# A change to a kernel

A Trainium2 kernel in raw Bass for eight cores. Each change is traced through the code before it is run; then its result is given, and at the end why.

## The inputs

From the reference program:

~~~python
kernel_name = 'mk_prb_d1_jaxref_2048_acd927'
def setup_inputs(seed: int = 0):
    np.random.seed(seed)
    _w = jnp.asarray
    def _L0_attn_setup():
        import jax, jax.numpy as jnp
        import numpy as np
        B, T, C = (2, 2048, 2048)
        H, KVH = (8, 2)
        DH = C // H
        ROPE_BASE = 10000.0
        NEG = -1000000000.0
        def _rope_tables(t, d):
            inv = 1.0 / ROPE_BASE ** (jnp.arange(0, d, 2, dtype=jnp.float32) / d)
            f = jnp.arange(t, dtype=jnp.float32)[:, None] * inv[None, :]
            cos = jnp.concatenate([jnp.cos(f), jnp.cos(f)], axis=-1)
            sin = jnp.concatenate([jnp.sin(f), jnp.sin(f)], axis=-1)
            return (cos, sin)
        def _apply_rope(x, cos, sin):
            d = x.shape[-1] // 2
            x1, x2 = (x[..., :d], x[..., d:])
            rot = jnp.concatenate([-x2, x1], axis=-1)
            return x * cos + rot * sin
        def _head_dirs():
            trig = np.array([[sx, sy, sz] for sx in (1.0, -1.0) for sy in (1.0, -1.0) for sz in (1.0, -1.0)], dtype=np.float32)
            return jnp.asarray(trig / np.sqrt(3.0))
        key = jax.random.key(seed)
        ks = jax.random.split(key, 6)
        s = 0.02
        return {'x': jax.random.normal(ks[0], (B, T, C), jnp.float32), 'Wq': jax.random.normal(ks[1], (C, H * DH), jnp.float32) * s, 'Wk': jax.random.normal(ks[2], (C, KVH * DH), jnp.float32) * s, 'Wv': jax.random.normal(ks[3], (C, KVH * DH), jnp.float32) * s, 'Wo': jax.random.normal(ks[4], (C, C), jnp.float32) * s, 'head_scales': jax.random.normal(ks[5], (H,), jnp.float32) * 0.1}
    _L0_attn_in = _L0_attn_setup()
    def _L0_ffn_setup():
        import jax, jax.numpy as jnp
        import numpy as np
        EPS = 1e-08
        def ternary_quantize(w):
            threshold = 0.7 * jnp.mean(jnp.abs(w), axis=-1, keepdims=True)
            q = jnp.where(w > threshold, 1.0, jnp.where(w < -threshold, -1.0, 0.0)).astype(w.dtype)
            return w + jax.lax.stop_gradient(q - w)
        key = jax.random.key(seed)
        k1, k2, k3 = jax.random.split(key, 3)
        B, S, D_in, D_out = (4, 2048, 2048, 2048)
        x = jax.random.normal(k1, (B, S, D_in), dtype=jnp.float32)
        bound = np.sqrt(6.0 / D_in)
        weight = jax.random.uniform(k2, (D_out, D_in), dtype=jnp.float32, minval=-bound, maxval=bound)
        bias = jax.random.normal(k3, (D_out,), dtype=jnp.float32) * 0.01
        return {'x': x, 'weight': weight, 'bias': bias}
    _L0_ffn_in = _L0_ffn_setup()
    _d = {
        "L0_attn_x": _L0_attn_in["x"],
        "L0_attn_Wq": _L0_attn_in["Wq"],
        "L0_attn_Wk": _L0_attn_in["Wk"],
        "L0_attn_Wv": _L0_attn_in["Wv"],
        "L0_attn_Wo": _L0_attn_in["Wo"],
        "L0_attn_head_scales": _L0_attn_in["head_scales"],
        "L0_ffn_weight": _L0_ffn_in["weight"],
        "L0_ffn_bias": _L0_ffn_in["bias"],
    }
    _x0 = _d["L0_attn_x"]
    _d["L0_attn_x"] = jax.random.normal(jax.random.fold_in(jax.random.key(seed), 1), (8, 2048, 2048), dtype=_x0.dtype)
    del _x0
    return _d
~~~

## The kernel

This version passes the check below. Parts that the changes do not touch are left out, as marked.

~~~python
import numpy as np
import ml_dtypes
import concourse.bass as bass
import concourse.mybir as mybir
from contextlib import ExitStack
from concourse.bass_utils import run_bass_kernel_spmd
F32 = mybir.dt.float32
BF16 = mybir.dt.bfloat16
AF = mybir.ActivationFunctionType
ALU = mybir.AluOpType
AX = mybir.AxisListType
bfd = ml_dtypes.bfloat16
B, T, C = 8, 2048, 2048
H, KVH, DH = 8, 2, 256
NT = T // 128
NCH = C // 128
NEG = -1.0e9
# ... lines 18 to 31 stand in the diff
    tb = trig.astype(bfd).astype(np.float32)
    dirs = np.zeros((128, 24), dtype=np.float32)
# ... lines 34 to 43 left out
_CONSTS = host_constants()
_CACHED = {}
def unit(u):
    h, qt = u // NT, u % NT
    return h, qt, qt // 4, qt % 4
def s_banks(u):
    _, qt, g, j = unit(u)
# ... lines 51 to 57 left out
JOBS = []
A_BANKS = 6
def _job(key, who):
    JOBS.append((key, who))
# ... lines 62 to 69 left out
for _tb in range(3):
    for _half in range(2):
        _job(("Q", 0, _tb, _half), "a")
# ... lines 73 to 115 stand in the diff
        _job(("OV", _h, _g, 0), "a")
        _job(("OV", _h, _g, 1), "a")
# ... lines 118 to 121 left out
JOB = {key: n for n, (key, _) in enumerate(JOBS)}
BANK = [n % A_BANKS if n < N_A else 4 + n % 4 for n in range(len(JOBS))]
# ... lines 124 to 129 left out
F_LIST = [key for key, _ in JOBS if key[0] == "F"]
F_NO = {key: k for k, key in enumerate(F_LIST)}
QP_NO = {key: k for k, key in enumerate(key for key, _ in JOBS if key[0] == "QP")}
# ... lines 133 to 140 stand in the diff
for _key, _who in TURNS:
    _c[_who] += 1
    TURNED.append((_who, _c[_who]))
ROPES = [("k", tb, kv) for tb in range(4) for kv in range(2)] + [("q", 0, tb) for tb in range(3)]
# ... lines 145 to 151 stand in the diff
        return JOB[("K", key[1], 2 * key[2])], JOB[("K", key[1], 2 * key[2] + 1)]
    return JOB[("Q", key[1], key[2], 0)], JOB[("Q", key[1], key[2], 1)]
def build_program():
    nc = bass.Bass("TRN2", target_bir_lowering=False)
    ap = {}
    def inp(name, shape, dt):
        ap[name] = nc.dram_tensor(name, shape, dt, kind="ExternalInput").ap()
# ... lines 159 to 162 left out
    inp("WV", [C, KVH * DH], F32)
    inp("WO", [C, C], F32)
# ... lines 165 to 178 stand in the diff
    with ExitStack() as ctx:
# ... lines 180 to 184 left out
        def new(name, cols, dt):
            size = cols * (4 if dt == F32 else 2)
            place[name] = top[0]
            top[0] += (size + 31) // 32 * 32
            assert top[0] <= nc.sbuf_usable_end, name
            return nc.alloc_sbuf_tensor_at(name, [128, cols], dt, offset=place[name])
        def over(name, cols, dt, where, shift=0):
            return nc.alloc_sbuf_tensor_at(name, [128, cols], dt, offset=place[where] + shift)
# ... lines 193 to 196 left out
        def sem(name):
            return ec(nc.semaphore(name))
# ... lines 199 to 209 stand in the diff
        eg = [new(f"eg{k}", T, BF16) for k in range(2)]
        pt = new("pt", NCH * 512, BF16)
        ptb = new("ptb", 12 * 512, BF16)
# ... lines 213 to 220 stand in the diff
        maskG = new("maskG_sb", 128, F32)
        hs = new("hs_sb", H, F32)
        hs2 = new("hs2", 2 * H, F32)
# ... lines 224 to 230 stand in the diff
        tqb = new("tqb", 4, F32)
        cm = new("cm", 2 * NT * H, F32)
        sums = [new(f"sums{k}", 8, F32) for k in range(2)]
# ... lines 234 to 254 stand in the diff
        def jbank(b):
            return ps_s[:, b * 512:(b + 1) * 512] if b < 4 else (ps_j + ps_t)[b - 4][:, :]
        def tbank(n):
            return ps_t[n % 2][:, :].bitcast(BF16)
        d_const = sem("d_const")
# ... lines 260 to 271 stand in the diff
        d_ao = [sem(f"d_ao{k}") for k in range(2)]
        d_aoT = [sem(f"d_aoT{k}") for k in range(H)]
        d_wo = [sem(f"d_wo{k}") for k in range(4)]
        d_yb = [sem(f"d_yb{k}") for k in range(NYB)]
        d_out = [sem(f"d_out{k}") for k in range(NYB)]
        p_turn = sem("p_turn")
        p_job = sem("p_job")
        p_s = sem("p_s")
        p_o = sem("p_o")
        a_turn = sem("a_turn")
        a_job = sem("a_job")
        a_sqrt = sem("a_sqrt")
        a_norm = sem("a_norm")
        a_abs = sem("a_abs")
# ... lines 286 to 288 left out
        v_job = sem("v_job")
        v_hs = sem("v_hs")
        v_st = sem("v_st")
        v_rp = sem("v_rp")
        v_cm = sem("v_cm")
        v_q = sem("v_q")
# ... lines 295 to 302 left out
        def copied(e, n):
            who, value = COPIED[n]
            e.wait_ge(a_job if who == "a" else v_job, value)
        def turned(e, n):
            who, value = TURNED[n]
            e.wait_ge(a_turn if who == "a" else v_turn, value)
# ... lines 309 to 321 stand in the diff
                    sp.wait_ge(d_y[k % 3], 16 * (k // 3))
# ... lines 323 to 357 stand in the diff
                if j == 0 and u >= 8:
                    _, _, g2, _ = unit(u - 8)
                    sp.wait_ge(p_job, JOB[("OV", unit(u - 8)[0], g2, 1)] + 1)
# ... lines 361 to 372 stand in the diff
                    else:
                        sp.wait_ge(v_cm, 2)
# ... lines 375 to 394 stand in the diff
                sp.wait_ge(d_pt[k], 16 * (NU // 4))
            for n in range(64):
                o, tb = n // 4, n % 4
                if n >= NYB:
                    sp.wait_ge(d_out[n % NYB], 16 * (n // NYB))
# ... lines 400 to 405 left out
        def _(gp):
# ... lines 407 to 410 left out
            for q in range(4):
                gp.dma_start(out=wk[:, q * 2048:(q + 1) * 2048].rearrange("p (c n) -> p c n", c=4),
                             in_=ap["WK"][q * 512:(q + 1) * 512, :].rearrange("(c p) n -> p c n", p=128)
# ... lines 414 to 439 stand in the diff
                if s >= 6 and (s - 6) % 4 == 0 and s - 3 < NU:
                    h, _, g, _ = unit(s - 3)
                    for half in range(2):
# ... lines 443 to 464 stand in the diff
                gp.dma_start(out=ap["OUTT"][o * 128:(o + 1) * 128, tb * 512:(tb + 1) * 512],
                             in_=yb[n % NYB][:]).then_inc(d_out[n % NYB], 16)
        @block.tensor
        def _(pe):
# ... lines 469 to 474 left out
            def turn(key, src, lo, cnt):
                n = TURN[key]
                if n >= 2:
                    turned(pe, n - 2)
                bank = tbank(n)
                for b in range(cnt):
                    m = pe.transpose(bank[:, b * 128:(b + 1) * 128],
                                     src[:, lo + b * 128:lo + (b + 1) * 128], ident[:])
                m.then_inc(p_turn, 1)
# ... lines 484 to 494 left out
            def by_block(key, weight, c0, c1, ready):
                n = JOB[key]
                tb = key[2] if key[0] != "K" else key[1]
                if c0 == 0:
                    ready()
                    open_job(n)
                o = jbank(BANK[n])
                for c in range(c0, c1):
                    x = (tb * NCH + c) * 512
                    m = pe.matmul(o, weight(c), xnT[:, x:x + 512], start=c == 0, stop=c == NCH - 1)
                if c1 == NCH:
                    m.then_inc(p_job, 1)
            def k_job(tb, mth):
                by_block(("K", tb, mth), lambda c: wk[:, c * 512 + mth * 128:c * 512 + mth * 128 + 128],
# ... lines 509 to 525 stand in the diff
                pe.wait_ge(v_rp, 4 * ROPE[("q", h, tb)] + 4)
                o = open_job(n)
                for j in range(4):
# ... lines 529 to 535 stand in the diff
                    for half in range(2):
# ... lines 537 to 541 left out
                            k_job(tt // 4 - 1, mth)
# ... lines 543 to 551 stand in the diff
            pe.wait_ge(v_cm, 2)
            o = open_job(JOB[("CM",)])
            for i, src in enumerate((cmx, cmn)):
                for qt in range(NT):
                    lo = (i * NT + qt) * H
                    m = pe.matmul(o[:, lo:lo + H], src[0:H, qt * 128:(qt + 1) * 128], ident[0:H, 0:H],
                                  start=True, stop=True)
# ... lines 559 to 571 stand in the diff
                if u == 0:
# ... lines 573 to 576 left out
                if j == 0:
                    pe.wait_ge(v_rp, 4 * ROPE[("q", h, g)] + 4)
                b0 = s_banks(u)[0] * 512
                q0 = qT[:, qt * 128:(qt + 1) * 128]
                q1 = qT[:, T + qt * 128:T + (qt + 1) * 128]
# ... lines 582 to 588 stand in the diff
                pe.matmul(ps_s[:, lo:lo + 128], ident[:], maskS[:], start=False, stop=True).then_inc(p_s, 1)
            def weigh(h, g, half):
# ... lines 591 to 594 left out
                o = open_job(n)
# ... lines 596 to 602 stand in the diff
            for s in range(NSLOT):
# ... lines 604 to 615 left out
            def obank(n):
                k = n % 8
# ... lines 618 to 624 stand in the diff
                    m.then_inc(p_o, 1)
            pe.wait_ge(a_es, NU)
# ... lines 627 to 634 left out
            for o in range(2, NT):
# ... lines 636 to 642 left out
                else:
                    for tb in range(4):
                        pe.wait_ge(v_o, 4 * (o - 2) + tb + 1)
                        for c in range(NCH):
# ... lines 647 to 653 stand in the diff
            def turn_x(tt):
                n = TURN[("x", tt, 1)]
                ve.wait_ge(p_turn, n + 1)
                dst = xnT[:].rearrange("p (tb c t) -> p tb c t", tb=4, c=NCH)
                lo = (tt % 4) * 128
                ve.tensor_copy(dst[:, tt // 4, 8:16, lo:lo + 128],
                               tbank(n).rearrange("p (c t) -> p c t", c=8)).then_inc(v_turn, 1)
            def rope(key):
                r = ROPE[key]
# ... lines 663 to 672 stand in the diff
                copied(ve, nA)
                copied(ve, nB)
                if key[0] == "q" and key[1] >= 1:
# ... lines 676 to 692 stand in the diff
                    v0 = 5 * tt
                    ve.wait_ge(d_xt[tt % 3], 16 * (tt // 3 + 1))
                    if tt >= 2:
                        ve.wait_ge(a_norm, tt - 1)
# ... lines 697 to 712 left out
                    v_copy(tt - 2)
# ... lines 714 to 731 stand in the diff
                k = QP_NO[key]
                o = jbank(BANK[n])
                cols = slice(h * NT + 4 * tb, h * NT + 4 * tb + 4)
                cmv = cm[:].rearrange("p (i q h) -> p i q h", i=2, h=H)
                ve.wait_ge(p_job, n + 1)
                if k >= 1:
                    ve.wait_ge(v_qp, 3 * k)
                ve.tensor_copy(qp[:, cols], o[:, 0:4]).then_inc(v_qp, 1)
                ve.scalar_tensor_tensor(tqa[:], o[:, 0:4], -1.0, cmv[:, 0, 4 * tb:4 * tb + 4, h],
                                        ALU.mult, ALU.mult).then_inc(v_qp, 1)
                ve.scalar_tensor_tensor(tqb[:], o[:, 0:4], -1.0, cmv[:, 1, 4 * tb:4 * tb + 4, h],
                                        ALU.mult, ALU.mult).then_inc(v_job, 1)
                copied(ve, n)
                ve.tensor_tensor(nmg[:, cols], tqa[:], tqb[:], ALU.min).then_inc(v_qp, 1)
            def f_copy(key):
                _, o, tb = key
                n = JOB[key]
                k = F_NO[key]
                ve.wait_ge(d_x[k % 3], 16 * (k // 3 + 1))
                ve.wait_ge(p_job, n + 1)
                ve.scalar_tensor_tensor(xy[k % 3][:], jbank(BANK[n]), bias[:, o:o + 1], xy[k % 3][:],
                                        ALU.add, ALU.add).then_inc(v_job, 1)
            copied(ve, JOB[("KP", 3)])
            ve.tensor_tensor_scan(cmx[0:H, :], kprow[0:H, :], kprow[0:H, :], -3.0e38, ALU.max, ALU.max
                                  ).then_inc(v_cm, 1)
# ... lines 757 to 763 stand in the diff
            ve.wait_ge(p_job, n + 1)
            ve.tensor_copy(cm[:], jbank(BANK[n])[:, 0:2 * NT * H]).then_inc(v_job, 1)
# ... lines 766 to 777 stand in the diff
                    ve.wait_ge(d_kpb[h % 2], 16 * (h // 2 + 1))
                if j == 0:
                    ve.wait_ge(v_qp, 3 * QP_NO[("QP", h, g)] + 3)
                if u >= 2:
                    ve.wait_ge(a_eg, u - 1)
                ve.scalar_tensor_tensor(gd[u % 2][:], kpb[h % 2][:, qt * 128:(qt + 1) * 128],
                                        qp[:, u:u + 1], maskG[:], ALU.mult, ALU.add).then_inc(v_gd, 1)
            diagonal(0)
# ... lines 786 to 791 stand in the diff
                    sm, e, g_ = sums[u % 2], es[u % 3], eg[u % 2]
# ... lines 793 to 808 left out
                if join:
# ... lines 810 to 819 stand in the diff
                    ve.tensor_scalar(e[:, 0:kl], e[:, 0:kl], sm[:, 6:7], None, ALU.mult).then_inc(v_sc, 1)
                    ve.wait_ge(v_sc, 2 * u + 2)
# ... lines 822 to 827 stand in the diff
# ... lines 828 to 831 left out
        def _(ac):
# ... lines 833 to 863 left out
            for tb in range(4):
                n = JOB[("KP", tb)]
# ... lines 866 to 901 stand in the diff
                ac.wait_ge(p_job, n + 1)
# ... lines 903 to 912 stand in the diff
                    kl = (qt + 1) * 128
                    if s >= 2:
                        ac.wait_ge(v_pc, s - 1)
                    ac.wait_ge(v_gd, s + 1)
# ... lines 917 to 926 left out
                if s < NU:
# ... lines 928 to 931 left out
                    ac.activation(es[s % 3][:, 0:kl], ps_s[:, b0:b0 + kl], AF.Exp, bias=nmx[s % 2][:],
                                  accum_out=sm[:, 0:1]).then_inc(a_es, 1)
                if s >= 6 and (s - 6) % 4 == 0 and s - 3 < NU:
# ... lines 935 to 940 stand in the diff
    x = np.ascontiguousarray(np.asarray(L0_attn_x, dtype=np.float32))
    wq = np.ascontiguousarray(np.asarray(L0_attn_Wq, dtype=np.float32))
    wk = np.ascontiguousarray(np.asarray(L0_attn_Wk, dtype=np.float32))
    wv = np.ascontiguousarray(np.asarray(L0_attn_Wv, dtype=np.float32))
    wo = np.ascontiguousarray(np.asarray(L0_attn_Wo, dtype=np.float32))
    hs = np.asarray(L0_attn_head_scales, dtype=np.float32)
    wf = np.ascontiguousarray(np.asarray(L0_ffn_weight, dtype=np.float32))
    bias = np.ascontiguousarray(np.asarray(L0_ffn_bias, dtype=np.float32).reshape(NCH, 128).T)
# ... lines 949 to 955 stand in the diff
# ... lines 956 to 970 left out
~~~

## The check

Each version is built for the chip and then run in the instruction-level simulator with its race detector on. The run must end, and the outputs must be finite and agree with the reference within bounds. A version can fail by a data race, a semaphore race, a deadlock, NaN or inf, wrong values, a read of memory that it has not written, or a refusal by the build. The simulator fills memory that was never written with NaN and refuses most reads of bytes that still belong to an earlier tile.

## Change 1, to the kernel above

~~~diff
--- before.py
+++ after.py
@@ -18,14 +18,13 @@
 SCALE = 1.0 / 16.0
 NU = H * NT
 NSLOT = NU + 3
-EARLY = 4
 def host_constants():
     d = {}
     inv = 1.0 / (10000.0 ** (np.arange(0, DH, 2, dtype=np.float64) / DH))
     t = np.arange(T, dtype=np.float64)
     f = t[:, None] * inv[None, :]
-    d["cosT"] = np.cos(f).T.astype(bfd).copy()
-    d["sinT"] = np.sin(f).T.astype(bfd).copy()
+    cs = np.stack([np.cos(f).T.astype(bfd), np.sin(f).T.astype(bfd)], axis=1)
+    d["CS"] = np.ascontiguousarray(cs.reshape(128, 2, 4, 512).transpose(2, 0, 1, 3).reshape(4, 128, 1024))
     d["ident"] = np.eye(128, dtype=bfd)
     trig = np.array([[sx, sy, sz] for sx in (1.0, -1.0) for sy in (1.0, -1.0)
                      for sz in (1.0, -1.0)], dtype=np.float64) / np.sqrt(3.0)
@@ -73,43 +72,55 @@
 _job(("CM",), "v")
 for _tb in range(3):
     _job(("QP", 0, _tb), "v")
-for _k in range(4 * EARLY):
-    _job(("F", _k // 4, _k % 4), "v")
 N_A = len(JOBS)
 def main_job(s):
     if s >= NU:
         return None
     h, qt, g, j = unit(s)
-    if j < 2 and (g == 0 or h < H - 1):
-        return ("Q", h, 3, j) if g == 0 else ("Q", h + 1, g - 1, j)
-    if h < H - 1:
-        if g >= 1 and j >= 2:
-            k = 6 * h + 2 * (g - 1) + j - 2
-            return ("F", EARLY + k // 4, k % 4)
-    elif 4 <= qt <= 9:
-        k = 6 * h + qt - 4
-        return ("F", EARLY + k // 4, k % 4)
-    return None
-def end_job(s):
-    if s >= NU:
-        return None
-    h, qt, g, j = unit(s)
-    if j == 3:
-        if g == 0:
-            return ("QP", h, 3)
-        if h < H - 1:
-            return ("QP", h + 1, g - 1)
-    return None
+    if qt < 2:
+        return ("Q", h, 3, qt)
+    if h == H - 1:
+        k = qt - 2 if qt < 6 else qt - 3 if 7 <= qt < 11 else None
+    elif g == 0:
+        k = j - 2
+    elif j < 2:
+        k = 2 * g + j
+    else:
+        return ("Q", h + 1, g - 1, j - 2)
+    return None if k is None else ("F", 2 * h + k // 4, k % 4)
 def rope_at(s):
     if s >= NU:
         return None
     h, qt, g, j = unit(s)
-    if j == 2:
-        if g == 0:
-            return (h, 3)
-        if h < H - 1:
-            return (h + 1, g - 1)
+    if qt == 2:
+        return (h, 3)
+    if j == 0 and g >= 2 and h < H - 1:
+        return (h + 1, g - 2)
+    if qt == 0 and h >= 1:
+        return (h, 2)
     return None
+def end_job(s):
+    pair = rope_at(s - 1) if s >= 1 else None
+    return ("QP",) + pair if pair else None
+def tern_step(s):
+    if s >= NU:
+        return None
+    h, qt, _, _ = unit(s)
+    if 1 <= qt <= 5:
+        return 2 * h + 1, qt - 2
+    if 8 <= qt <= 12 and h < H - 1:
+        return 2 * h + 2, qt - 9
+    return None
+def tern_load(s):
+    if s >= NU or unit(s)[0] == H - 1:
+        return None
+    h, qt, _, _ = unit(s)
+    return 2 * h + 2 if qt == 6 else 2 * h + 3 if qt == 13 else None
+def tern_turn(s):
+    if s >= NU:
+        return None
+    h, qt, _, _ = unit(s)
+    return 2 * h + 1 if qt == 6 else 2 * h + 2 if qt == 14 and h < H - 1 else None
 for _s in range(NSLOT):
     if _s >= 6 and (_s - 6) % 4 == 0 and _s - 3 < NU:
         _h, _, _g, _ = unit(_s - 3)
@@ -133,8 +144,6 @@
 TURNS = []
 for _tt in range(NT):
     TURNS += [(("x", _tt, 0), "a"), (("x", _tt, 1), "v")]
-for _o in range(NT):
-    TURNS += [(("w", _o, 0), "a"), (("w", _o, 1), "a")]
 TURN = {key: n for n, (key, _) in enumerate(TURNS)}
 _c = {"a": 0, "v": 0}
 TURNED = []
@@ -145,7 +154,10 @@
 for _s in range(NU):
     if rope_at(_s):
         ROPES.append(("q",) + rope_at(_s))
-R_A = len([key for key in ROPES if key[0] == "k" or key[1:] in ((0, 0), (0, 1), (0, 2))])
+R_A = 11
+CS_LAST = [2 * tb + 1 for tb in range(4)] + list(range(8, len(ROPES)))
+CS_TB = [tb for tb in range(4)] + [key[2] for key in ROPES[8:]]
+CS_OF = [r // 2 if r < 8 else r - 4 for r in range(len(ROPES))]
 ROPE = {key: r for r, key in enumerate(ROPES)}
 def pair_jobs(key):
     if key[0] == "k":
@@ -165,14 +177,12 @@
     inp("WF", [C, C], F32)
     inp("BIAS", [128, NCH], F32)
     inp("HS", [128, H], F32)
-    inp("cosT", [128, T], BF16)
-    inp("sinT", [128, T], BF16)
+    inp("CS", [4, 128, 1024], BF16)
     inp("ident", [128, 128], BF16)
     inp("dirs", [128, 24], BF16)
     inp("maskS", [128, 128], BF16)
     inp("maskG", [128, 128], F32)
     ap["OUTT"] = nc.dram_tensor("OUTT", [C, T], F32, kind="ExternalOutput").ap()
-    qf_dram = nc.dram_tensor("qf_dram", [NT, 128, C], BF16, kind="Internal").ap()
     kp_dram = nc.dram_tensor("kp_dram", [H, T], BF16, kind="Internal").ap()
     ao_dram = nc.dram_tensor("ao_dram", [2 * H, 128, T], BF16, kind="Internal").ap()
     y_dram = nc.dram_tensor("y_dram", [C, T], F32, kind="Internal").ap()
@@ -199,11 +209,11 @@
         xnT = new("xnT", 4 * NCH * 512, BF16)
         kT = new("kT", 4 * T, BF16)
         vt = new("vt", NT * 512, BF16)
-        wq = [new(f"wq{k}", NCH * 256, BF16) for k in range(2)]
+        wq = new("wq", NCH * 256, BF16)
+        wf = new("wf", C, F32)
         qT = new("qT", 2 * T, BF16)
-        qf = [new(f"qf{k}", C, BF16) for k in range(2)]
-        cosT = new("cosT_sb", T, BF16)
-        sinT = new("sinT_sb", T, BF16)
+        qf = new("qf", C, BF16)
+        cs = [new(f"cs{k}", 1024, BF16) for k in range(2)]
         raw0 = new("raw0", 1024, BF16)
         kpb = [new(f"kpb{k}", T, BF16) for k in range(2)]
         es = [new(f"es{k}", T, BF16) for k in range(3)]
@@ -213,8 +223,8 @@
         xy = [new(f"xy{k}", 512, F32) for k in range(3)]
         ao = [new(f"ao{k}", 512, BF16) for k in range(2)]
         gd = [new(f"gd{k}", 128, F32) for k in range(2)]
-        qst0 = over("qst0", C, BF16, "ptb")
-        raw = [raw0, over("raw1", 1024, BF16, "ptb", 4096)]
+        tern = new("tern", C, BF16)
+        ltn = new("ltn", 1024, BF16)
         ident = new("ident_sb", 128, BF16)
         dirs = new("dirs_sb", 24, BF16)
         maskS = new("maskS_sb", 128, BF16)
@@ -224,7 +234,7 @@
         bias = new("bias_sb", NCH, F32)
         bst = [new(f"bst{k}", 24, F32) for k in range(2)]
         st = [new(f"st{k}", 8, F32) for k in range(2)]
-        thr = [new(f"thr{k}", 2, F32) for k in range(2)]
+        thr = new("thr", 2, F32)
         qp = new("qp", H * NT, F32)
         nmg = new("nmg", H * NT, F32)
         tqa = new("tqa", 4, F32)
@@ -234,21 +244,21 @@
         nmx = [new(f"nmx{k}", 1, F32) for k in range(2)]
         wv = over("wv", NCH * 512, BF16, "pt")
         wk = over("wk", NCH * 512, BF16, "es0")
-        xt = [over("xt0", C, F32, "qT"), over("xt1", C, F32, "qf0"), over("xt2", C, F32, "kpb0")]
+        xt = [over("xt0", C, F32, "qT"), over("xt1", C, F32, "ptb"), over("xt2", C, F32, "kpb0")]
         xn = [over("xn0", C, BF16, "eg1"), over("xn1", C, BF16, "xy0")]
-        wf = [over("wf0", C, F32, "es0"), over("wf1", C, F32, "pt")]
-        ltn = over("ltn", C, BF16, "pt", 8192)
-        tern = [over("tern0", C, BF16, "es2"), over("tern1", C, BF16, "pt", 12288)]
-        qfa = [qf[0], qf[1], over("qfa2", C, BF16, "wq1"), over("qfa3", C, BF16, "wq1", 4096)]
-        qst = [qst0, over("qst1", C, BF16, "eg0")]
+        raw = [raw0, over("raw1", 1024, BF16, "ptb", 8192)]
         kprow = over("kprow", T, BF16, "kpb1")
         cmx = over("cmx", T, BF16, "eg0")
         cmn = over("cmn", T, BF16, "eg1")
         aoT = over("aoT", 2 * H * T, BF16, "xnT")
-        wo = [over("wo0", NCH * 512, BF16, "wq0"), over("wo1", NCH * 512, BF16, "kT"),
-              over("wo2", NCH * 512, BF16, "vt"), over("wo3", NCH * 512, BF16, "pt")]
+        wo = [[over("wo0a", 4096, BF16, "wq"), over("wo0b", 4096, BF16, "wf")],
+              [over("wo1a", 4096, BF16, "kT", 8192), over("wo1b", 4096, BF16, "vt")],
+              [over("wo2a", 4096, BF16, "kT"), over("wo2b", 4096, BF16, "vt", 8192)],
+              [over("wo3a", 4096, BF16, "pt"), over("wo3b", 4096, BF16, "pt", 8192)]]
         NYB = 10
         yb = [over(f"yb{k}", 512, F32, "es0", 2048 * k) for k in range(NYB)]
+        def kcol(kv, half, lo):
+            return ((1 - kv) * 2 + half) * T + lo
         ps_s = ec(nc.psum_tensor("ps_s", [128, 2048], F32))
         ps_j = [ec(nc.psum_tensor(f"ps_j{k}", [128, 512], F32)) for k in range(2)]
         ps_t = [ec(nc.psum_tensor(f"ps_t{k}", [128, 512], F32)) for k in range(2)]
@@ -260,12 +270,12 @@
         d_xt = [sem(f"d_xt{k}") for k in range(3)]
         d_wv = sem("d_wv")
         d_wk = sem("d_wk")
-        d_wq = [sem(f"d_wq{k}") for k in range(2)]
-        d_wf = [sem(f"d_wf{k}") for k in range(2)]
+        d_wq = sem("d_wq")
+        d_wf = sem("d_wf")
+        d_cs = [sem(f"d_cs{k}") for k in range(2)]
         d_kp = sem("d_kp")
-        d_qst = [sem(f"d_qst{k}") for k in range(2)]
         d_kpb = [sem(f"d_kpb{k}") for k in range(2)]
-        d_qf = [sem(f"d_qf{k}") for k in range(2)]
+        d_qf = sem("d_qf")
         d_x = [sem(f"d_x{k}") for k in range(3)]
         d_y = [sem(f"d_y{k}") for k in range(3)]
         d_pt = [sem(f"d_pt{k}") for k in range(4)]
@@ -309,13 +319,19 @@
         @block.sync
         def _(sp):
             for dst, src in ((ident, "ident"), (dirs, "dirs"), (maskS, "maskS"), (maskG, "maskG"),
-                             (hs, "HS"), (bias, "BIAS"), (cosT, "cosT"), (sinT, "sinT")):
+                             (hs, "HS"), (bias, "BIAS")):
                 sp.dma_start(out=dst[:], in_=ap[src][:]).then_inc(d_const, 16)
+            def load_cs(n):
+                if n >= 2:
+                    sp.wait_ge(v_rp, 4 * CS_LAST[n - 2] + 4)
+                sp.dma_start(out=cs[n % 2][:], in_=ap["CS"][CS_TB[n]]).then_inc(d_cs[n % 2], 16)
             for tt in range(NT):
                 if tt >= 3:
                     sp.wait_ge(a_norm, tt - 2)
                 sp.dma_start(out=xt[tt % 3][:], in_=ap["X"][tt * 128:(tt + 1) * 128, :]
                              ).then_inc(d_xt[tt % 3], 16)
+                if tt in (3, 4, 11, 15):
+                    load_cs((3, 4, 11, 15).index(tt))
             def load_xT(k):
                 _, o, tb = F_LIST[k]
                 if k >= 3:
@@ -323,35 +339,19 @@
                 sp.dma_start(out=xy[k % 3][:],
                              in_=ap["XT"][o * 128:(o + 1) * 128, tb * 512:(tb + 1) * 512]
                              ).then_inc(d_x[k % 3], 16)
-            for o in range(NT):
-                if o < 2:
-                    last = ("K", 3, 3) if o == 0 else ("V", NT - 1)
-                    sp.wait_ge(p_job, JOB[last] + 1)
-                else:
-                    sp.wait_ge(v_q, 3 * (o - 2) + 3)
-                sp.dma_start(out=wf[o % 2][:], in_=ap["WF"][o * 128:(o + 1) * 128, :]
-                             ).then_inc(d_wf[o % 2], 16)
-                if o == 1:
-                    sp.wait_ge(p_turn, TURN[("x", NT - 1, 1)] + 1)
-                    for k in range(2):
-                        load_xT(k)
-                if o >= 3:
-                    load_xT(o - 1)
-                if o == 3:
-                    sp.wait_ge(d_kp, 16)
-                    sp.dma_start(out=kpb[0][:], in_=kp_dram[0].partition_broadcast(128)
-                                 ).then_inc(d_kpb[0], 16)
-            nx = NT - 1
-            for k in range(2):
-                load_xT(nx)
-                nx += 1
-            def load_qf(o):
-                sp.wait_ge(p_job, JOB[("F", o - 2 if o >= EARLY + 2 else o - EARLY, 3)] + 1)
-                sp.dma_start(out=qf[o % 2][:], in_=qf_dram[o]).then_inc(d_qf[o % 2], 16)
-            for k in range(2):
-                sp.wait_ge(d_qst[k], 16 * (NT - EARLY) // 2)
-            load_qf(EARLY)
-            load_qf(EARLY + 1)
+            def turn_tern(o):
+                sp.wait_ge(v_q, 5 * o + 5)
+                if o >= 1:
+                    sp.wait_ge(p_job, JOB[("F", o - 1, 3)] + 1)
+                sp.dma_start(out=qf[:].rearrange("p (c n) -> p c n", n=128), in_=tern[:],
+                             transpose=True).then_inc(d_qf, 16)
+            sp.wait_ge(p_turn, TURN[("x", NT - 1, 1)] + 1)
+            load_xT(0)
+            load_cs(4)
+            turn_tern(0)
+            sp.wait_ge(d_kp, 16)
+            sp.dma_start(out=kpb[0][:], in_=kp_dram[0].partition_broadcast(128)).then_inc(d_kpb[0], 16)
+            load_cs(5)
             def turn_p(u):
                 h, qt, g, j = unit(u)
                 dst = (pt if g % 2 else ptb)[:].rearrange("p (c q) -> p c q", q=512)
@@ -361,12 +361,19 @@
                 sp.wait_ge(v_pc, u + 1)
                 sp.dma_start(out=dst[:, 0:qt + 1, j * 128:(j + 1) * 128], in_=es[u % 3][:, 0:(qt + 1) * 128],
                              transpose=True).then_inc(d_pt[u % 4], 16)
+            next_cs = 6
             for s in range(NU + 2):
                 if s >= 2:
                     turn_p(s - 2)
                 if s >= NU:
                     continue
                 h, qt, g, j = unit(s)
+                if tern_turn(s):
+                    turn_tern(tern_turn(s))
+                if rope_at(s):
+                    if next_cs < len(CS_TB):
+                        load_cs(next_cs)
+                    next_cs += 1
                 if qt == 2 and h < H - 1:
                     if h >= 1:
                         sp.wait_ge(a_eg, NT * h)
@@ -375,20 +382,12 @@
                     sp.dma_start(out=kpb[(h + 1) % 2][:], in_=kp_dram[h + 1].partition_broadcast(128)
                                  ).then_inc(d_kpb[(h + 1) % 2], 16)
                 key = main_job(s)
-                if key and key[0] == "F":
-                    _, o, tb = key
-                    if nx < len(F_LIST):
-                        load_xT(nx)
-                        nx += 1
-                    if tb == 0 and EARLY + 2 <= o + 1 < NT:
-                        load_qf(o + 1)
-            sp.wait_ge(p_job, max(JOB[F_LIST[-1]], JOB[("Q", H - 1, 3, 1)]) + 1)
-            for h in range(H):
-                for k in range(2):
-                    sp.wait_ge(d_ao[k], 16 * 4 * (h + 1))
-                sp.dma_start(out=aoT[:, 2 * h * T:(2 * h + 2) * T].rearrange("p (c t) -> p c t", c=2),
-                             in_=ao_dram[2 * h:2 * h + 2].rearrange("c p t -> p c t")
-                             ).then_inc(d_aoT[h], 16)
+                if key and key[0] == "F" and F_NO[key] + 1 < len(F_LIST):
+                    load_xT(F_NO[key] + 1)
+            sp.wait_ge(d_ao[0], 16 * 4 * H)
+            sp.wait_ge(d_ao[1], 16 * 4 * H)
+            sp.dma_start(out=aoT[:, 2 * (H - 1) * T:].rearrange("p (c t) -> p c t", c=2),
+                         in_=ao_dram[2 * H - 2:2 * H].rearrange("c p t -> p c t")).then_inc(d_aoT[H - 1], 16)
             for k in range(3):
                 sp.wait_ge(d_y[k], 16 * len([f for f in range(len(F_LIST)) if f % 3 == k]))
             for k in range(4):
@@ -414,26 +413,32 @@
                              ).then_inc(d_wk, 16)
             def load_wq(h):
                 for q in range(4):
-                    gp.dma_start(out=wq[h % 2][:, q * 1024:(q + 1) * 1024].rearrange("p (c n) -> p c n", c=4),
+                    gp.dma_start(out=wq[:, q * 1024:(q + 1) * 1024].rearrange("p (c n) -> p c n", c=4),
                                  in_=ap["WQ"][q * 512:(q + 1) * 512, h * 256:(h + 1) * 256]
-                                 .rearrange("(c p) n -> p c n", p=128)).then_inc(d_wq[h % 2], 16)
+                                 .rearrange("(c p) n -> p c n", p=128)).then_inc(d_wq, 16)
+            def load_wf(o):
+                if o >= 1:
+                    gp.wait_ge(v_q, 5 * (o - 1) + 5)
+                for q in range(2):
+                    gp.dma_start(out=wf[:, q * 1024:(q + 1) * 1024],
+                                 in_=ap["WF"][o * 128:(o + 1) * 128, q * 1024:(q + 1) * 1024]).then_inc(d_wf, 16)
+            def load_wo(i):
+                for q in range(4):
+                    gp.dma_start(out=wo[i][q // 2][:, (q % 2) * 2048:(q % 2 + 1) * 2048]
+                                 .rearrange("p (c n) -> p c n", c=4),
+                                 in_=ap["WO"][q * 512:(q + 1) * 512, i * 512:(i + 1) * 512]
+                                 .rearrange("(c p) n -> p c n", p=128)).then_inc(d_wo[i], 16)
             load_wq(0)
             def store_y(k):
                 _, o, tb = F_LIST[k]
                 copied(gp, JOB[F_LIST[k]])
                 gp.dma_start(out=y_dram[o * 128:(o + 1) * 128, tb * 512:(tb + 1) * 512],
                              in_=xy[k % 3][:]).then_inc(d_y[k % 3], 16)
+            gp.wait_ge(a_norm, 9)
+            load_wf(0)
+            load_wf(1)
             copied(gp, JOB[("KP", 3)])
             gp.dma_start(out=kp_dram, in_=kprow[0:H, :]).then_inc(d_kp, 16)
-            for o in range(NT):
-                if o >= EARLY:
-                    turned(gp, TURN[("w", o, 1)])
-                    gp.dma_start(out=qf_dram[o], in_=qst[o % 2][:]).then_inc(d_qst[o % 2], 16)
-                if o >= 1:
-                    store_y(o - 1)
-            store_y(NT - 1)
-            gp.wait_ge(p_job, JOB[("F", EARLY - 1, 3)] + 1)
-            load_wq(1)
             for s in range(NSLOT):
                 if s >= 1 and main_job(s - 1) and main_job(s - 1)[0] == "F":
                     store_y(F_NO[main_job(s - 1)])
@@ -443,22 +448,26 @@
                         copied(gp, JOB[("OV", h, g, half)])
                         gp.dma_start(out=ao_dram[2 * h + half][:, g * 512:(g + 1) * 512],
                                      in_=ao[half][:]).then_inc(d_ao[half], 16)
-                if s < NU and s % NT == 2:
-                    h = s // NT
+                if s >= NU:
+                    continue
+                h, qt, _, _ = unit(s)
+                if qt == 2:
                     gp.wait_ge(p_job, JOB[("Q", h, 3, 1)] + 1)
-                    if h + 2 < H:
-                        load_wq(h + 2)
-                    if h == H - 1:
-                        for q in range(4):
-                            gp.dma_start(out=wo[0][:, q * 2048:(q + 1) * 2048].rearrange("p (c n) -> p c n", c=4),
-                                         in_=ap["WO"][q * 512:(q + 1) * 512, 0:512]
-                                         .rearrange("(c p) n -> p c n", p=128)).then_inc(d_wo[0], 16)
+                    if h + 1 < H:
+                        load_wq(h + 1)
+                if tern_load(s):
+                    load_wf(tern_load(s))
+                if h == 4 and qt == 8:
+                    gp.wait_ge(p_s, 4 * NT)
+                    gp.wait_ge(p_job, JOB[("OV", 3, 3, 1)] + 1)
+                    load_wo(1)
+                if h == H - 1 and qt == 7:
+                    gp.wait_ge(v_q, 5 * NT)
+                    load_wo(0)
+            gp.wait_ge(p_s, NU)
             gp.wait_ge(p_job, len(JOBS))
-            for i in range(1, 4):
-                for q in range(4):
-                    gp.dma_start(out=wo[i][:, q * 2048:(q + 1) * 2048].rearrange("p (c n) -> p c n", c=4),
-                                 in_=ap["WO"][q * 512:(q + 1) * 512, i * 512:(i + 1) * 512]
-                                 .rearrange("(c p) n -> p c n", p=128)).then_inc(d_wo[i], 16)
+            for i in range(2, 4):
+                load_wo(i)
             for n in range(64):
                 o, tb = n // 4, n % 4
                 gp.wait_ge(v_o, n + 1)
@@ -509,17 +518,12 @@
                          0, NCH, lambda: pe.wait_ge(d_wk, 16 * 4))
             def q_part(key, c0, c1):
                 _, h, tb, half = key
-                by_block(key, lambda c: wq[h % 2][:, c * 256 + half * 128:c * 256 + half * 128 + 128],
-                         c0, c1, lambda: pe.wait_ge(d_wq[h % 2], 64 * (h // 2 + 1)))
+                by_block(key, lambda c: wq[:, c * 256 + half * 128:c * 256 + half * 128 + 128],
+                         c0, c1, lambda: pe.wait_ge(d_wq, 64 * (h + 1)))
             def f_part(key, c0, c1):
                 _, o, tb = key
-                w = qfa[o] if o < EARLY else qf[o % 2]
-                def ready():
-                    if o < EARLY:
-                        turned(pe, TURN[("w", o, 1)])
-                    else:
-                        pe.wait_ge(d_qf[o % 2], 16 * ((o - EARLY) // 2 + 1))
-                by_block(key, lambda c: w[:, c * 128:(c + 1) * 128], c0, c1, ready)
+                by_block(key, lambda c: qf[:, c * 128:(c + 1) * 128], c0, c1,
+                         lambda: pe.wait_ge(d_qf, 16 * (o + 1)))
             def qp_job(key):
                 _, h, tb = key
                 n = JOB[key]
@@ -529,7 +533,7 @@
                     lo = tb * 512 + j * 128
                     m = pe.matmul(o[:, j:j + 1], qT[:, lo:lo + 128], dirs[:, h:h + 1], start=True, stop=True)
                 m.then_inc(p_job, 1)
-            pe.wait_ge(d_const, 16 * 8)
+            pe.wait_ge(d_const, 16 * 6)
             for tt in range(NT + 1):
                 if tt < NT:
                     pe.wait_ge(a_norm, tt + 1)
@@ -543,9 +547,11 @@
             for tb in range(4):
                 pe.wait_ge(v_rp, 4 * ROPE[("k", tb, 1)] + 4)
                 o = open_job(JOB[("KP", tb)])
-                pe.matmul(o[0:H, :], dirs[:, 8:16], kT[:, tb * 512:(tb + 1) * 512], start=True, stop=False)
-                pe.matmul(o[0:H, :], dirs[:, 16:24], kT[:, 2 * T + tb * 512:2 * T + (tb + 1) * 512],
-                          start=False, stop=True).then_inc(p_job, 1)
+                for kv in range(KVH):
+                    k0 = kcol(kv, 0, tb * 512)
+                    m = pe.matmul(o[0:H, :], dirs[:, 8 + 8 * kv:16 + 8 * kv], kT[:, k0:k0 + 512],
+                                  start=kv == 0, stop=kv == KVH - 1)
+                m.then_inc(p_job, 1)
             for tb in range(3):
                 for half in range(2):
                     q_part(("Q", 0, tb, half), 0, NCH)
@@ -559,13 +565,6 @@
             m.then_inc(p_job, 1)
             for tb in range(3):
                 qp_job(("QP", 0, tb))
-            for o in range(NT):
-                pe.wait_ge(v_q, 3 * o + 3)
-                for half in range(2):
-                    turn(("w", o, half), tern[o % 2], half * 1024, 8)
-                if o >= 1:
-                    f_part(F_LIST[o - 1], 0, NCH)
-            f_part(F_LIST[NT - 1], 0, NCH)
             def scores(u):
                 h, qt, g, j = unit(u)
                 kv = h // 4
@@ -582,7 +581,7 @@
                 for kt in range(g + 1):
                     w = 512 if kt < g else (j + 1) * 128
                     o = ps_s[:, b0 + kt * 512:b0 + kt * 512 + w]
-                    k0 = 2 * kv * T + kt * 512
+                    k0 = kcol(kv, 0, kt * 512)
                     pe.matmul(o, q0, kT[:, k0:k0 + w], start=True, stop=False)
                     m = pe.matmul(o, q1, kT[:, k0 + T:k0 + T + w], start=False, stop=kt < g)
                 lo = b0 + qt * 128
@@ -596,7 +595,7 @@
                 last = 4 * g + 3
                 for kc in range(last + 1):
                     q0 = max(0, kc - 4 * g) * 128
-                    v0 = kc * 512 + (h // 4) * 256 + half * 128
+                    v0 = (h // 4) * NT * 256 + kc * 256 + half * 128
                     m = pe.matmul(o[:, q0:512], vt[:, v0:v0 + 128], p[:, kc * 512 + q0:(kc + 1) * 512],
                                   start=kc == 0, stop=kc == last)
                 m.then_inc(p_job, 1)
@@ -618,7 +617,7 @@
                 return ps_s[:, k * 512:(k + 1) * 512] if k < 4 else (ps_t + ps_j)[k - 4][:, :]
             def o_mm(o, tb, c):
                 m = pe.matmul(obank(4 * o + tb),
-                              wo[o // 4][:, c * 512 + (o % 4) * 128:c * 512 + (o % 4) * 128 + 128],
+                              wo[o // 4][c // 8][:, (c % 8) * 512 + (o % 4) * 128:(c % 8) * 512 + (o % 4) * 128 + 128],
                               aoT[:, c * T + tb * 512:c * T + (tb + 1) * 512],
                               start=c == 0, stop=c == NCH - 1)
                 if c == NCH - 1:
@@ -647,7 +646,7 @@
                             o_mm(o, tb, c)
         @block.vector
         def _(ve):
-            ve.wait_ge(d_const, 16 * 8)
+            ve.wait_ge(d_const, 16 * 6)
             hs2v = hs2[:].rearrange("p (a b) -> p a b", b=2)
             ve.tensor_scalar(hs2v[:, :, 0], hs[:], -1.0, 1.0, ALU.mult, ALU.add).then_inc(v_hs, 1)
             ve.tensor_copy(hs2v[:, :, 1], hs[:]).then_inc(v_hs, 1)
@@ -663,10 +662,12 @@
                 x = raw_of(r)
                 nA, nB = pair_jobs(key)
                 tb = key[1] if key[0] == "k" else key[2]
-                cs = cosT[:, tb * 512:(tb + 1) * 512].unsqueeze(1).broadcast_to([128, 2, 512])
-                sn = sinT[:, tb * 512:(tb + 1) * 512].unsqueeze(1).broadcast_to([128, 2, 512])
+                m = CS_OF[r]
+                cos = cs[m % 2][:, 0:512].unsqueeze(1).broadcast_to([128, 2, 512])
+                sin = cs[m % 2][:, 512:1024].unsqueeze(1).broadcast_to([128, 2, 512])
                 if key[0] == "k":
-                    home = kT[:, 2 * key[2] * T:(2 * key[2] + 2) * T].rearrange("p (a t) -> p a t", a=2)
+                    k0 = kcol(key[2], 0, 0)
+                    home = kT[:, k0:k0 + 2 * T].rearrange("p (a t) -> p a t", a=2)
                 else:
                     home = qT[:].rearrange("p (a t) -> p a t", a=2)
                 out = home[:, :, tb * 512:(tb + 1) * 512]
@@ -676,17 +677,19 @@
                     ve.wait_ge(p_s, (key[1] - 1) * NT + 4 * tb + 4)
                 elif key[0] == "q":
                     ve.wait_ge(a_norm, NT)
+                ve.wait_ge(d_cs[m % 2], 16 * (m // 2 + 1))
                 x3 = x[:].rearrange("p (a t) -> p a t", a=2)
-                ve.tensor_tensor(out, x3, cs, ALU.mult).then_inc(v_rp, 1)
+                ve.tensor_tensor(out, x3, cos, ALU.mult).then_inc(v_rp, 1)
                 ve.wait_ge(v_rp, 4 * r + 1)
-                ve.tensor_tensor(x3, x3, sn, ALU.mult).then_inc(v_rp, 1)
+                ve.tensor_tensor(x3, x3, sin, ALU.mult).then_inc(v_rp, 1)
                 ve.wait_ge(v_rp, 4 * r + 2)
                 ve.tensor_tensor(out[:, 0, :], out[:, 0, :], x[:, 512:1024], ALU.subtract).then_inc(v_rp, 1)
                 ve.tensor_tensor(out[:, 1, :], out[:, 1, :], x[:, 0:512], ALU.add).then_inc(v_rp, 1)
             def v_copy(tt):
                 n = JOB[("V", tt)]
                 ve.wait_ge(p_job, n + 1)
-                ve.tensor_copy(vt[:, tt * 512:(tt + 1) * 512], jbank(BANK[n])).then_inc(v_job, 1)
+                ve.tensor_copy(vt[:].rearrange("p (kv t n) -> p kv t n", kv=KVH, n=256)[:, :, tt, :],
+                               jbank(BANK[n]).rearrange("p (kv n) -> p kv n", kv=KVH)).then_inc(v_job, 1)
             for tt in range(NT + 3):
                 if tt < NT:
                     x, b, t = xt[tt % 3], bst[tt % 2], st[tt % 2]
@@ -714,18 +717,18 @@
                 if tt >= 3 and (tt - 3) % 4 == 3:
                     for kv in range(2):
                         rope(("k", (tt - 3) // 4, kv))
-            def ternary(o):
-                w, q, t = wf[o % 2], tern[o % 2], thr[o % 2]
-                v0 = 3 * o
-                ve.wait_ge(a_abs, o + 1)
-                ve.tensor_scalar(t[:, 1:2], t[:, 0:1], 0.7 / C, None, ALU.mult).then_inc(v_q, 1)
-                ve.wait_ge(v_q, v0 + 1)
-                ve.tensor_scalar(ltn[:], w[:], -1.0, t[:, 1:2], ALU.mult, ALU.is_gt).then_inc(v_q, 1)
-                if o >= 2:
-                    ve.wait_ge(p_turn, TURN[("w", o - 2, 1)] + 1)
-                ve.wait_ge(v_q, v0 + 2)
-                ve.scalar_tensor_tensor(q[:], w[:], t[:, 1:2], ltn[:], ALU.is_gt, ALU.subtract
-                                        ).then_inc(v_q, 1)
+            def ternary(o, k):
+                v0 = 5 * o
+                lo = slice((k // 2) * 1024, (k // 2) * 1024 + 1024)
+                if k == 0:
+                    ve.wait_ge(a_abs, o + 1)
+                    ve.tensor_scalar(thr[:, 1:2], thr[:, 0:1], 0.7 / C, None, ALU.mult).then_inc(v_q, 1)
+                ve.wait_ge(v_q, v0 + k + 1)
+                if k % 2 == 0:
+                    ve.tensor_scalar(ltn[:], wf[:, lo], -1.0, thr[:, 1:2], ALU.mult, ALU.is_gt).then_inc(v_q, 1)
+                else:
+                    ve.scalar_tensor_tensor(tern[:, lo], wf[:, lo], thr[:, 1:2], ltn[:], ALU.is_gt, ALU.subtract
+                                            ).then_inc(v_q, 1)
             def qp_copy(key):
                 _, h, tb = key
                 n = JOB[key]
@@ -757,7 +760,8 @@
             ve.tensor_tensor_scan(cmn[0:H, :], kprow[0:H, :], kprow[0:H, :], 3.0e38, ALU.min, ALU.min
                                   ).then_inc(v_cm, 1)
             rope(("q", 0, 0))
-            ternary(0)
+            for k in range(4):
+                ternary(0, k)
             rope(("q", 0, 1))
             rope(("q", 0, 2))
             n = JOB[("CM",)]
@@ -766,12 +770,6 @@
             copied(ve, n)
             for tb in range(3):
                 qp_copy(("QP", 0, tb))
-            for o in range(1, NT):
-                ternary(o)
-                if o >= 2:
-                    f_copy(F_LIST[o - 2])
-            f_copy(F_LIST[NT - 2])
-            f_copy(F_LIST[NT - 1])
             def diagonal(u):
                 h, qt, g, j = unit(u)
                 if qt == 0:
@@ -786,6 +784,10 @@
             for s in range(NSLOT):
                 u = s - 1
                 join = 0 <= u < NU
+                if s >= 1 and main_job(s - 1) and main_job(s - 1)[0] == "F":
+                    f_copy(main_job(s - 1))
+                if s >= 1 and end_job(s - 1):
+                    qp_copy(end_job(s - 1))
                 if join:
                     h, qt, _, _ = unit(u)
                     kl = (qt + 1) * 128
@@ -810,10 +812,6 @@
                     ve.wait_ge(v_sm, 3 * u + 2)
                     ve.tensor_tensor(sm[:, 6:8], sm[:, 4:6], hs2[:, 2 * h:2 * h + 2], ALU.mult
                                      ).then_inc(v_sm, 1)
-                if s >= 1 and main_job(s - 1) and main_job(s - 1)[0] == "F":
-                    f_copy(main_job(s - 1))
-                if s >= 1 and end_job(s - 1):
-                    qp_copy(end_job(s - 1))
                 if join:
                     ve.wait_ge(v_sm, 3 * u + 3)
                     ve.tensor_scalar(g_[:, 0:kl], g_[:, 0:kl], sm[:, 7:8], None, ALU.mult).then_inc(v_sc, 1)
@@ -822,6 +820,8 @@
                     ve.tensor_tensor(e[:, 0:kl], e[:, 0:kl], g_[:, 0:kl], ALU.add).then_inc(v_pc, 1)
                 if rope_at(s):
                     rope(("q",) + rope_at(s))
+                if tern_step(s) and tern_step(s)[1] >= 0:
+                    ternary(*tern_step(s))
             for n in range(64):
                 ve.wait_ge(d_yb[n % NYB], 16 * (n // NYB + 1))
                 ve.wait_ge(p_o, n + 1)
@@ -866,36 +866,14 @@
                 ac.wait_ge(p_job, n + 1)
                 ac.copy(kprow[0:H, tb * 512:(tb + 1) * 512], jbank(BANK[n])[0:H, :]).then_inc(a_job, 1)
             def row_sum(o):
-                ac.wait_ge(d_wf[o % 2], 16 * (o // 2 + 1))
-                if o >= 2:
-                    ac.wait_ge(p_turn, TURN[("w", o - 2, 1)] + 1)
-                    ac.wait_ge(v_q, 3 * (o - 2) + 3)
-                ac.activation(tern[o % 2][:], wf[o % 2][:], AF.Abs, accum_out=thr[o % 2][:, 0:1]
-                              ).then_inc(a_abs, 1)
-            def turn_w(o):
-                for half in range(2):
-                    n = TURN[("w", o, half)]
-                    ac.wait_ge(p_turn, n + 1)
-                    if o >= EARLY:
-                        if half == 0 and o >= EARLY + 2:
-                            ac.wait_ge(d_qst[o % 2], 16 * ((o - EARLY) // 2))
-                        if half == 0 and o == EARLY + 1:
-                            ac.wait_ge(p_job, JOB[("CM",)] + 1)
-                        dst = qst[o % 2]
-                    else:
-                        dst = qfa[o]
-                    ac.copy(dst[:, half * 1024:(half + 1) * 1024], tbank(n)).then_inc(a_turn, 1)
+                ac.wait_ge(d_wf, 32 * (o + 1))
+                if o >= 1:
+                    ac.wait_ge(d_qf, 16 * o)
+                ac.activation(tern[:], wf[:], AF.Abs, accum_out=thr[:, 0:1]).then_inc(a_abs, 1)
             row_sum(0)
             for tb in range(3):
                 for half in range(2):
                     pair_copy(("q", 0, tb), half)
-                if tb == 0:
-                    row_sum(1)
-            for o in range(2, NT + 2):
-                if o >= 2:
-                    turn_w(o - 2)
-                if o < NT:
-                    row_sum(o)
             def out_copy(h, g, half):
                 n = JOB[("OV", h, g, half)]
                 m = 4 * h + g
@@ -903,10 +881,6 @@
                 if m >= 1:
                     ac.wait_ge(d_ao[half], 16 * m)
                 ac.copy(ao[half][:], jbank(BANK[n])).then_inc(a_job, 1)
-            ac.wait_ge(v_q, 3 * NT)
-            ac.wait_ge(p_turn, TURN[("w", NT - 1, 1)] + 1)
-            for k in range(2):
-                ac.wait_ge(d_qst[k], 16 * (NT - EARLY) // 2)
             for s in range(NSLOT):
                 if s < NU:
                     h, qt, g, j = unit(s)
@@ -935,6 +909,15 @@
                     oh, _, og, _ = unit(s - 3)
                     out_copy(oh, og, 0)
                     out_copy(oh, og, 1)
+                if tern_step(s) and tern_step(s)[1] < 0:
+                    row_sum(tern_step(s)[0])
+                if s >= NU - 5 and s < NU + 2:
+                    k = s - NU + 5
+                    ac.wait_ge(p_job, JOB[F_LIST[-1]] + 1)
+                    for half in range(2):
+                        ac.wait_ge(d_ao[half], 16 * 4 * (k + 1))
+                    ac.dma_start(out=aoT[:, 2 * k * T:(2 * k + 2) * T].rearrange("p (c t) -> p c t", c=2),
+                                 in_=ao_dram[2 * k:2 * k + 2].rearrange("c p t -> p c t")).then_inc(d_aoT[k], 16)
     return nc
 def _prepare(L0_attn_x, L0_attn_Wq, L0_attn_Wk, L0_attn_Wv, L0_attn_Wo,
              L0_attn_head_scales, L0_ffn_weight, L0_ffn_bias):
@@ -949,7 +932,7 @@
     hs_rep = np.ascontiguousarray(np.broadcast_to(hs[None, :], (128, H)))
     base = {
         "WQ": wq, "WK": wk, "WV": wv, "WO": wo, "WF": wf, "BIAS": bias, "HS": hs_rep,
-        "cosT": _CONSTS["cosT"], "sinT": _CONSTS["sinT"], "ident": _CONSTS["ident"],
+        "CS": _CONSTS["CS"], "ident": _CONSTS["ident"],
         "dirs": _CONSTS["dirs"], "maskS": _CONSTS["maskS"], "maskG": _CONSTS["maskG"],
     }
     in_maps = []
~~~

### Trace

1. Hunks in order:
 - Constants: `EARLY` goes; `cosT`/`sinT` become `CS` [4,128,1024].
 - Schedule: `main_job`, `rope_at`, `end_job` are rewritten; `tern_step`, `tern_load`, `tern_turn` are new; the early F jobs and the w turns go.
 - Rope tables: `R_A = 11`, `CS_LAST`, `CS_TB`, `CS_OF`.
 - DRAM: `CS` input in, `qf_dram` out.
 - SBUF: one `wq`, one `wf`, one `qf`, `cs` ×2, own `tern` and `ltn`, one `thr`; `xt1` and `raw1` move within `ptb`; `wo` is split in halves; `kcol` swaps the kv halves of kT.
 - Semaphores: single `d_wq`, `d_wf`, `d_qf`; new `d_cs` pair; `d_qst` goes.
 - Sync queue: six constants, `load_cs`, `turn_tern`, a new slot loop, and only the last `aoT` load.
 - GpSimd queue: `load_wf`, `load_wo`, `load_wq` moved.
 - Tensor: F weights come from `qf`; the w turns and the F phase go; vt layout and `kcol`.
 - Vector: rope reads `cs`; the ternary is cut into four pieces per row block; the order inside a slot changes.
 - Scalar: `row_sum` on single buffers, `turn_w` gone, `aoT` loads issued here.

2. SBUF space. Removed: one wq 8192, one qf 4096, cosT and sinT 8192, which is 20480 bytes. Added: wf 8192, cs 4096, tern 4096, ltn 2048, which is 18432 bytes. One `thr` is dropped too. The total shrinks, so this closes.

3. Overlays in the early phase. `xt1` takes bytes 0..8191 of `ptb` (12288 bytes). `raw1` is at shift 8192 with 2048 bytes, ending at 10240. They do not meet. `xt2` covers kpb0 and kpb1 (8192 bytes); kpb0 is loaded only after `sp.wait_ge(d_kp, 16)`, long after the x phase. `xn1` lies on xy0 and xy1, and `load_xT(0)` follows `sp.wait_ge(p_turn, TURN[("x", NT - 1, 1)] + 1)`, the last transpose that reads xn. `tern`, `ltn` and `wf` own their bytes. No fault here.

4. Constants: the load loop has six entries, and tensor and vector wait `16 * 6`. Counts agree.

5. Rope numbering. `ROPES` begins with eight k entries (r = 0..7), then `("q", 0, tb) for tb in range(3)` gives r = 8, 9, 10. The slot loop appends from there; the first is `rope_at(2)`, since `qt == 2` returns (0, 3), so r = 11. For s = 0, `qt == 0 and h >= 1` is false, and s = 1 gives nothing. `CS_OF[r]` is r // 2 for k ropes and r - 4 after: r = 8, 9, 10, 11 use table loads 4, 5, 6, 7. `CS_TB[4..7]` is 0, 1, 2, 3, the right blocks.

6. Table loads in the x phase. `if tt in (3, 4, 11, 15)` issues loads 0, 1, 2, 3. Load 2 waits v_rp for 4*CS_LAST[0]+4 = 8, which is r = 1. That rope comes when vector reaches tt = 6, and the x tiles up to 11 have been issued by then. Load 3 waits 16 (r = 3), reached at vector tt = 10, and stands at tt = 15 in the sync queue. These close. Each load waits for the rope that used its slot, so one load per `d_cs` semaphore is in flight.

7. Does the early ternary chain hang? GpSimd: `load_wf(0)` after `a_norm` 9, then `load_wf(1)` waits `v_q` 5. Vector does `rope(("q", 0, 0))`, needing d_cs[0] >= 48, which loads 0, 2 and 4 give. Load 4 waits v_rp 24 (r = 5) and is issued before `turn_tern(0)`. `row_sum(0)` needs d_wf 32, two pieces of 16, and gives a_abs 1. `ternary(0, 0..3)` then raises v_q: k = 0 adds two, and each other k adds one, total 5. GpSimd goes on, stores `kp_dram`, and d_kp reaches 16. `turn_tern(0)` passes at v_q 5 and the kpb load follows.

8. `load_cs(5)` is next on the sync queue; it waits v_rp 4*CS_LAST[3]+4 = 32, met by r = 7. `rope(("q", 0, 1))` waits d_cs[1] >= 16*(5//2+1) = 48, given by loads 1, 3, 5. It runs.

9. Who issues load 6, which `rope(("q", 0, 2))` needs? That rope has r = 10, m = 6, and executes `ve.wait_ge(d_cs[m % 2], 16 * (m // 2 + 1))`, that is d_cs[0] >= 64. Slot 0 has loads 0, 2, 4 by then: 48. The missing 16 can come only from `load_cs(6)`, since `d_cs` is incremented nowhere else in the printed code, and the wait list of that rope is printed.

10. The sync queue after `load_cs(5)` has only the definition of `turn_p`, then `next_cs = 6` and the slot loop. Trip s = 0: no `turn_p`, `rope_at(0)` is None, `main_job(0)` is a Q job. Trip s = 1: the same. Trip s = 2: first `if s >= 2: turn_p(s - 2)`, so `turn_p(0)`; only further down `if rope_at(s):` reaches `load_cs(next_cs)` with 6.

11. `turn_p(0)` contains `sp.wait_ge(v_pc, u + 1)`, that is v_pc >= 1. `v_pc` is raised by the line `ve.tensor_tensor(e[:, 0:kl], e[:, 0:kl], g_[:, 0:kl], ALU.add).then_inc(v_pc, 1)` inside vector's slot loop, at s = 1 (u = 0). Vector comes to that loop only after `rope(("q", 0, 2))`, the CM copy, three `qp_copy` calls and `diagonal(0)`. The vector stream is in program order; the Trainium skill states a strict FIFO for VectorE.

12. So vector waits for d_cs[0] = 64, from a DMA that stands behind sync's wait for v_pc = 1, which stands behind that vector wait. This is a closed cycle, with no timing in it. Could another instruction raise v_pc beforehand? The only printed increment is the join line, and the passing code waited for `v_pc, u + 1` as a count per joined unit, so an earlier increment is not consistent with that. The cycle stands.

13. Is it a one-time lag? At s = 2 the loop issues only load 6, while vector's rope at s = 2 needs load 7. The load index trails by one throughout, so the preamble is one load short for this loop.

14. Remaining places, briefly. Tensor stops at `qp_job(("QP", 0, 2))`, waiting v_rp 44. The wf reload waits v_q of the previous block, `row_sum` waits d_qf before rewriting `tern`, and `turn_tern` waits p_job of the previous block's last F job before rewriting `qf`. kT and vt writers and readers use the same new layout (`kcol`; `kv t n` against `(h // 4) * NT * 256 + kc * 256`). None of the early places checked gives an earlier race. The later `wo` and `aoT` reloads are never reached.

15. Weighing: the only fault found is the cycle of steps 9 to 12. It is certain on every schedule and lies before the first unit's probabilities are joined, so nothing later can be met first. The forecast is a hang, with vector at the third q rope and sync at `turn_p(0)`.

Verdict before the run: it deadlocks (chance of passing: 3 in 100).

### Result

The version deadlocked.

~~~text
DeadlockException: Deadlock detected!
simulate(): machine quiescent with 5 timeline(s) still parked — deadlock:
  Core 0: DVE waits for SP, SP waits for DVE.
  Core 0: DVE is stuck at I-8146 (EventSemaphore, just before kernel.py:682): d_cs0 (Sem108) is 48 and must be >= 64. SP I-179 (DMACopy, kernel.py:327) would add 16, but comes 3 instructions after I-176, where SP is stuck; 14 more instructions would add to it.
  Core 0: SP is stuck at I-176 (EventSemaphore, just before kernel.py:362): v_pc (Sem181) is 0 and must be >= 1. DVE I-8197 (TensorTensor, kernel.py:820) would add 1, but comes 51 instructions after I-8146, where DVE is stuck; 127 more instructions would add to it.
  Core 0: ACT is stuck at I-11480 (EventSemaphore, just before kernel.py:896): v_gd (Sem177) is 0 and must be >= 1. DVE I-8178 (TensorScalarPtr, kernel.py:781) would add 1, but comes 32 instructions after I-8146, where DVE is stuck; 127 more instructions would add to it.
  Core 0: PE is stuck at I-2423 (EventSemaphore, just before kernel.py:534): v_rp (Sem173) is 40 and must be >= 44. DVE I-8147 (TensorTensor, kernel.py:682) would add 1, but comes 1 instruction after I-8146, where DVE is stuck; 119 more instructions would add to it.
  Core 0: PL is stuck at I-863 (EventSemaphore, just before kernel.py:416): p_job (Sem159) is 45 and must be >= 48. PE I-2428 (Matmult, kernel.py:534) would add 1, but comes 5 instructions after I-2423, where PE is stuck; 215 more instructions would add to it.
~~~

## Trying a fix

Steps 9 to 13 found this. The message's d_cs0 at 48 instead of 64 is the missing `load_cs(6)` (SP I-179), standing behind SP's wait for v_pc 1 at I-176, whose increment (I-8197) follows DVE's stuck I-8146. Load 6 belongs in the preamble, and the loop must start at 7.

~~~diff
--- before.py
+++ after.py
@@ -353,4 +353,5 @@
             sp.dma_start(out=kpb[0][:], in_=kp_dram[0].partition_broadcast(128)).then_inc(d_kpb[0], 16)
             load_cs(5)
+            load_cs(6)
             def turn_p(u):
                 h, qt, g, j = unit(u)
@@ -362,5 +363,5 @@
                 sp.dma_start(out=dst[:, 0:qt + 1, j * 128:(j + 1) * 128], in_=es[u % 3][:, 0:(qt + 1) * 128],
                              transpose=True).then_inc(d_pt[u % 4], 16)
-            next_cs = 6
+            next_cs = 7
             for s in range(NU + 2):
                 if s >= 2:
~~~

Load 6 waits only for v_rp 36, from r = 8, which needs load 4. The 29 slot ropes then take loads 7 to 35, each issued in its own slot after `turn_p(s - 2)`, whose v_pc count comes one vector slot earlier. Every load still waits for the last reader of its buffer. The risk is a fault in the slot loop or the late `wo` and `aoT` loads, which the hang hid. Chance of passing: 80 in 100.

The patched version passed the check.

The run confirms the two edited lines, and the slot loop and the late `wo` and `aoT` loads that the hang hid also pass; the patched version was not run on a chip. The patch cures the fault and adds no wait to the slot loop. It keeps no table ahead: each slot rope's load is issued in its own slot, behind `turn_p(s - 2)`. The loop now ends with load 35, the last of the 36 entries in `CS_TB`; from 6 its 29 loads would have ended at 34. The guard on `next_cs` excludes no load in either version.

## Why change 1 failed

The rule: a load that the consumer needs before it can raise a count must not stand, in the issuing queue, behind a wait for that count. Before the change `cosT` and `sinT` were loaded whole among the constants, and vector waited for them once on `d_const`, so no rope depended on a later place in the sync queue for its tables.

A chip would hang as well. The waits form a cycle whatever the timing, and the Trainium skill's page on debugging hangs names an unsatisfiable set of semaphore waits as a cause.

The trace in hindsight. The forecast was right. Steps 9 to 12 decided it: the wait for 64 against 48, load 6 behind `turn_p(0)`, and `v_pc` behind the same rope. The first run settles step 12's doubt about another early `v_pc` increment: the count stood at 0.

Step 13's count, one load short for the loop, is what the patched version supplies, and its pass bears the count out.

Step 12 rested partly on left-out vector lines. Step 14's claims on later reloads were not reached by the first run; the patched version ran through them and passed. One printed description is false: step 1 says that `xt1` moves within `ptb`, but the diff moves it there from `qf0`, and only `raw1` moves within `ptb`. Step 3 places both rightly, so the forecast does not rest on it. Step 6 is also wrong that the x tiles up to 11 have been issued when vector reaches tt = 6: tile 11 waits for `a_norm` 9, which needs vector's statistics of tile 8. Load 2 still closes, because its wait needs only the rope at tt = 6, and the first rope that needs load 2 comes at tt = 14.

To carry over. When table loads move from up-front transfers to a two-slot ring, count the loads issued before each of the issuing queue's waits on the consumer, and compare that count with the highest load the consumer needs before it can satisfy that wait.
